# A change to a kernel

A Trainium2 kernel in Tile for eight cores. Each change is traced through the code before it is run; then its result is given, and at the end why.

## The inputs

From the reference program:

~~~python
kernel_name = 'mk_adj_resnorm_d1_adj_512_66fe6e'
~~~

The reference program's inputs, by name, type and shape, before any split over the cores:

~~~text
x: bfloat16 [128, 128, 512]
adj: bfloat16 [128, 128, 128]
L0_gnn_W1: bfloat16 [1024, 512]
L0_gnn_b1: bfloat16 [1024]
L0_gnn_gamma: bfloat16 [1024]
L0_gnn_beta: bfloat16 [1024]
L0_gnn_W2: bfloat16 [512, 1024]
L0_gnn_b2: bfloat16 [512]
~~~

## The kernel

This version passes the check below.

~~~python
import numpy as np
from concourse import bass, mybir
from concourse.libnrt import PhysicalAddress, get_dma_mask_from_physical, logical_to_physical_core_id
N_CORES = 8
G = 16
C = 128
D = 512
HID = 1024
HT = HID // 128
DK = D // 128
GROUPS = [2] * 7 + [1, 1]
SENDS = [(2 * k, 2, 0, 512) for k in range(3)] + [(g, 1, 0, 512) for g in range(6, 15)] + [
    (15, 1, 0, 256), (15, 1, 256, 256)]
N_DRAM = 3
EPS = 1e-5
FLT_MIN = 1.1754943508222875e-38
def input_shard_spec():
    m = ("core_a", "core_b", "hbm")
    return {
        "x": (m, None, None),
        "adj": (m, None, None),
        "L0_gnn_W2": (m, None),
    }
def kernel(tc, ins, outs):
    nc = tc.nc
    bf = mybir.dt.bfloat16
    f32 = mybir.dt.float32
    AF = mybir.ActivationFunctionType
    OP = mybir.AluOpType
    AX = mybir.AxisListType
    ET = mybir.EngineType
    x, adj = ins["x"], ins["adj"]
    w1, w2 = ins["L0_gnn_W1"], ins["L0_gnn_W2"]
    b1, b2 = ins["L0_gnn_b1"], ins["L0_gnn_b2"]
    gamma, beta = ins["L0_gnn_gamma"], ins["L0_gnn_beta"]
    out = outs[0]
    recv_dram = [nc.dram_tensor(f"recv_d{k}", (7, SENDS[k][1], C, D), bf) for k in range(N_DRAM)]
    from contextlib import ExitStack
    with ExitStack() as es:
        P = lambda name, bufs=1: es.enter_context(tc.sbuf_pool(name=name, bufs=bufs))
        const = P("const")
        recvp = P("recvp")
        ap_ = P("ap", 2)
        axp = P("axp", 2)
        rtp = P("rtp", 2)
        r2p = P("r2p", 2)
        xpp = P("xpp", 2)
        tp = P("tp", 3)
        zp = P("zp", 3)
        resp = P("resp", 3)
        smp = P("smp", 3)
        PS = lambda name, bufs: es.enter_context(tc.psum_pool(name=name, bufs=bufs))
        ps_u = PS("ps_u", 2)
        ps_z = PS("ps_z", 2)
        ps_y = PS("ps_y", 1)
        ps_p = PS("ps_p", 2)
        ps_s = PS("ps_s", 1)
        recv = [None] * N_DRAM + [
            recvp.tile([128, 7, SENDS[k][1], SENDS[k][3]], bf, name=f"recv{k}") for k in range(N_DRAM, len(SENDS))
        ]
        xt = const.tile([128, G, D], bf, name="xt")
        adjt = const.tile([128, 4, 512], bf, name="adjt")
        wb = const.tile([128, 4, 128], bf, name="wb")
        w1n = const.tile([128, 8, 512], bf, name="w1n")
        w1T = const.tile([128, 8, 4, 128], bf, name="w1T")
        w2n = const.tile([64, HID], bf, name="w2n")
        vecs = const.tile([24, 128], bf, name="vecs")
        vcol = const.tile([128, 24], f32, name="vcol")
        vcolb = const.tile([128, 24], bf, name="vcolb")
        b2n = const.tile([128, D], bf, name="b2n")
        b2h = const.tile([128, D], bf, name="b2h")
        gall = const.tile([128, 8, 576], bf, name="gall")
        ident = const.tile([128, 128], bf, name="ident")
        ident2 = const.tile([128, 128], bf, name="ident2")
        ones = const.tile([128, 128], bf, name="ones")
        ind = const.tile([128, 4], bf, name="ind")
        epst = const.tile([128, 1], f32, name="epst")
        AT = const.tile([128, G, 128], bf, name="AT")
        def load_adj(q):
            nc.sync.dma_start(out=adjt[:, q, :], in_=adj[4 * q:4 * q + 4].rearrange("g (p i) e -> (g p) (i e)", i=4))
        def load_wb(q0, q1):
            src = adj[:, 0, :].rearrange("(q g) e -> g q e", g=4)[:, q0:q1, :].unsqueeze(1).to_broadcast(
                [4, 32, q1 - q0, 128])
            nc.sync.dma_start(out=wb[:, q0:q1, :], in_=src)
        def load_w1(c):
            nc.sync.dma_start(out=w1n[:, 2 * c:2 * c + 2, :],
                              in_=w1[256 * c:256 * c + 256, :].rearrange("(t p) d -> p t d", p=128))
        def load_x(eng, g0, n):
            eng.dma_start(out=xt[:, g0:g0 + n, :], in_=x[g0:g0 + n].rearrange("g c d -> c g d"))
        es2 = ExitStack()
        es2.enter_context(tc.manual_schedule())
        load_adj(0)
        load_wb(0, 1)
        load_w1(0)
        load_x(nc.sync, 0, 2)
        load_w1(1)
        nc.sync.dma_start(out=w2n[:], in_=w2[:, :])
        load_w1(2)
        load_w1(3)
        load_x(nc.sync, 2, 2)
        load_adj(1)
        load_wb(1, 2)
        nc.sync.dma_start(out=b2n[:], in_=b2[:].unsqueeze(0).to_broadcast([128, D]))
        for q in (2, 3):
            load_adj(q)
            load_wb(q, q + 1)
        nc.vector.memset(ones[:], 1.0)
        nc.gpsimd.affine_select(
            out=ident[:], in_=ones[:], compare_op=OP.is_equal, fill=0.0, base=0,
            pattern=[[-1, 128]], channel_multiplier=1)
        nc.vector.memset(epst[:], EPS)
        for i, v in enumerate((b1, gamma, beta)):
            nc.gpsimd.dma_start(out=vecs[8 * i:8 * i + 8, :], in_=v[:].rearrange("(t p) -> t p", p=128))
        nc.gpsimd.affine_select(
            out=ident2[:], in_=ones[:], compare_op=OP.is_equal, fill=0.0, base=0,
            pattern=[[-1, 128]], channel_multiplier=1)
        nc.gpsimd.tensor_scalar(out=ident2[:], in0=ident2[:], scalar1=2.0, scalar2=None, op0=OP.mult)
        nc.vector.memset(ind[:], 0.0)
        for g in range(4):
            nc.vector.memset(ind[32 * g:32 * g + 32, g:g + 1], 1.0)
        warm = smp.tile([128, 1], f32, name="warm")
        nc.scalar.activation(warm[:], epst[:], AF.Sqrt)
        groups = [list(range(8))]
        shared = [gall[:]] + [r[:] for r in recv if r is not None] + [r[:] for r in recv_dram]
        n_steps = len(GROUPS)
        starts = [sum(GROUPS[:k]) for k in range(n_steps)]
        with tc.collective(replica_groups=groups, shared_outs=shared, sems=1 + len(SENDS)) as cc:
            def a_pre(q):
                H = ap_.tile([128, 4, 128], bf, name="H")
                a = adjt[:, q, :].rearrange("k (i e) -> k i e", i=4)
                nc.vector.tensor_scalar(out=H[:], in0=a, scalar1=0.0, scalar2=None, op0=OP.not_equal)
                prod = ap_.tile([128, 4, 128], bf, name="prod", bufs=1)
                dsum = smp.tile([128, 4], f32, name="dsum")
                for i in range(4):
                    nc.vector.scalar_tensor_tensor(out=prod[:, i, :], in0=a[:, i, :], scalar=0.0, in1=wb[:, q, :],
                                                   op0=OP.not_equal, op1=OP.mult, accum_out=dsum[:, i:i + 1])
                dn = smp.tile([128, 4], f32, name="dn")
                nc.vector.tensor_scalar(out=dn[:], in0=dsum[:], scalar1=FLT_MIN, scalar2=None, op0=OP.max)
                nc.vector.reciprocal(dn[:], dn[:])
                nc.vector.scalar_tensor_tensor(out=dn[:], in0=dsum[:], scalar=0.0, in1=dn[:],
                                               op0=OP.is_gt, op1=OP.mult)
                Hd = ap_.tile([128, 4, 128], bf, name="Hd")
                for i in range(4):
                    nc.vector.tensor_scalar(out=Hd[:, i, :], in0=H[:, i, :], scalar1=dn[:, i:i + 1], scalar2=None,
                                            op0=OP.mult)
                return H, Hd
            def a_t1(H):
                pdeg = ps_s.tile([128, 4], f32, name="sp")
                for i in range(4):
                    nc.tensor.matmul(pdeg[:], lhsT=H[:, i, :], rhs=ind[:], start=(i == 0), stop=(i == 3))
                bi = smp.tile([128, 4], f32, name="bi")
                nc.vector.tensor_scalar(out=bi[:], in0=pdeg[:], scalar1=1.0, scalar2=None, op0=OP.max)
                nc.vector.reciprocal(bi[:], bi[:])
                pT = ps_p.tile([128, 2, 4, 128], bf, name="pp")
                for i in range(4):
                    nc.tensor.transpose(pT[:, 0, i, :], H[:, i, :], ident[:])
                htb = ap_.tile([128, 512], bf, name="htb")
                nc.scalar.copy(htb[:].rearrange("e (k i) -> e i k", i=4), pT[:, 0])
                return pT, htb, bi
            def a_t2(Hd, pT, bi, halves=1):
                for i in range(4):
                    nc.tensor.transpose(pT[:, 1, i, :], Hd[:, i, :], ident[:])
                hts = ap_.tile([128, 512], bf, name="hts")
                w = 4 // halves
                for h in range(halves):
                    gsl = slice(h * w, h * w + w)
                    nc.vector.tensor_tensor(
                        out=hts[:].rearrange("e (g p i) -> e i g p", g=4, i=4)[:, :, gsl],
                        in0=pT[:, 1].rearrange("e i (g p) -> e i g p", g=4)[:, :, gsl],
                        in1=bi[:, gsl].unsqueeze(1).unsqueeze(3).to_broadcast([128, 4, w, 32]), op=OP.mult)
                return hts
            def a_s(q, htb, hts, g0=0, g1=4):
                pS = ps_p.tile([128, g1 - g0, 128], f32, name="pp")
                for g in range(g0, g1):
                    cs = slice(128 * g, 128 * g + 128)
                    nc.tensor.matmul(pS[:, g - g0, :], lhsT=htb[:, cs], rhs=hts[:, cs], start=True, stop=True)
                nc.scalar.copy(AT[:, 4 * q + g0:4 * q + g1, :], pS[:])
            def w1_chunk(c, pool, name, engs):
                pw = pool.tile([128, 2, 4, 128], bf, name=name)
                for t in range(2):
                    for dk in range(DK):
                        nc.tensor.transpose(pw[:, t, dk, :], w1n[:, 2 * c + t, dk * 128:(dk + 1) * 128], ident[:])
                if engs == "a":
                    nc.scalar.copy(w1T[:, 2 * c:2 * c + 2], pw[:])
                else:
                    nc.vector.tensor_copy(w1T[:, 2 * c:2 * c + 2], pw[:])
            def ax_mm(g):
                px = ps_p.tile([128, DK, 128], f32, name="pp")
                for dk in range(DK):
                    nc.tensor.matmul(px[:, dk, :], lhsT=xt[:, g, dk * 128:(dk + 1) * 128],
                                     rhs=AT[:, g, :], start=True, stop=True)
                return px
            def build_ax(g0, n, engs):
                ax = axp.tile([128, DK, n, 128], bf, name="ax")
                for j in range(n):
                    px = ax_mm(g0 + j)
                    if engs[j] == "a":
                        nc.scalar.copy(ax[:, :, j, :], px[:])
                    else:
                        nc.vector.tensor_copy(ax[:, :, j, :], px[:])
                return ax
            H, Hd = a_pre(0)
            pT, htb, bi = a_t1(H)
            w1_chunk(0, ps_u, "pu", "a")
            hts = a_t2(Hd, pT, bi, 2)
            pv = ps_s.tile([128, 24], f32, name="sp")
            nc.tensor.matmul(pv[:], lhsT=vecs[:], rhs=ident[:24, :24], start=True, stop=True)
            nc.vector.tensor_copy(vcol[:], pv[:])
            nc.vector.tensor_copy(vcolb[:], pv[:])
            pg = ps_y.tile([128, 8, 64], bf, name="py")
            for t in range(HT):
                nc.tensor.transpose(pg[:, t, :], w2n[:, t * 128:(t + 1) * 128], ident[:64, :64])
            w2T = const.tile([128, 8, 64], bf, name="w2T")
            nc.vector.tensor_copy(w2T[:], pg[:])
            a_s(0, htb, hts, 0, 2)
            wg = tp.tile([128, 8, 64], f32, name="tt")
            nc.gpsimd.tensor_tensor(out=wg[:], in0=w2T[:],
                                    in1=vcol[:, 8:16].unsqueeze(2).to_broadcast([128, 8, 64]), op=OP.mult)
            ax = build_ax(0, GROUPS[0], "va")
            w1_chunk(1, ps_u, "pu", "v")
            def w2_mid():
                pb = ps_s.tile([128, 2, 64], f32, name="sp")
                for m in range(2):
                    for t in range(HT):
                        nc.tensor.matmul(pb[:, m, :],
                                         lhsT=vcolb[:, 8 * (m + 1) + t:8 * (m + 1) + t + 1].to_broadcast([128, 128]),
                                         rhs=w2T[:, t, :], start=(t == 0), stop=(t == HT - 1))
                gs = const.tile([128, 576], bf, name="gs")
                mean = const.tile([128, 64], f32, name="mean")
                nc.vector.tensor_scalar(out=mean[:], in0=pb[:, 0, :], scalar1=1.0 / HID, scalar2=None, op0=OP.mult)
                nc.vector.tensor_tensor(out=gs[:, 0:512].rearrange("p (t o) -> p t o", t=8), in0=wg[:],
                                        in1=mean[:].unsqueeze(1).to_broadcast([128, 8, 64]), op=OP.subtract)
                nc.vector.tensor_copy(gs[:, 512:576], pb[:, 1, :])
                inc = cc.remote_dma_broadcast_einops(
                    gall[:], gs[:], remote_sem=cc.sems[0], repeat="R p f -> S p R f")
                for g in range(4, G, 4):
                    load_x(nc.gpsimd, g, 4)
                nc.gpsimd.tensor_scalar(out=b2h[:], in0=b2n[:], scalar1=0.5, scalar2=None, op0=OP.mult)
                return inc
            def layer1(k, n, ax, hooks, rT, alt=None, dve=()):
                for t in range(HT):
                    pool, nm = alt if alt and t % 2 else (ps_u, "pu")
                    pu = pool.tile([128, n * 128], f32, name=nm)
                    for dk in range(DK):
                        nc.tensor.matmul(pu[:], lhsT=w1T[:, t, dk, :],
                                         rhs=ax[:, dk].rearrange("p a b -> p (a b)"),
                                         start=(dk == 0), stop=(dk == DK - 1))
                    if t in dve:
                        nc.vector.tensor_scalar(out=rT[:, t, :], in0=pu[:], scalar1=vcol[:, t:t + 1], scalar2=0.0,
                                                op0=OP.add, op1=OP.max)
                    else:
                        nc.scalar.activation(rT[:, t, :], pu[:], AF.Relu, bias=vcol[:, t:t + 1], scale=1.0)
                    if t in hooks:
                        hooks[t]()
                return rT, r2
            def trees_pool(n, rT):
                sl = r2p.tile([128, 2, 2, n * 128], bf, name="sl")
                if n > 1:
                    s1 = r2p.tile([128, 4, n * 128], bf, name="s1")
                    nc.gpsimd.tensor_tensor(out=s1[:], in0=rT[:, 0:4, :], in1=rT[:, 4:8, :], op=OP.add)
                    nc.gpsimd.tensor_tensor(out=sl[:, 0], in0=s1[:, 0:2, :], in1=s1[:, 2:4, :], op=OP.add)
                return sl
            def squares(rT, r2, hs=(0, 1)):
                for h in hs:
                    nc.scalar.activation(r2[:, 4 * h:4 * h + 4, :], rT[:, 4 * h:4 * h + 4, :], AF.Square)
            def trees(n, r2, sl, eng=None):
                eng = eng or nc.vector
                l1 = r2p.tile([128, 4, n * 128], bf, name="l1")
                eng.tensor_tensor(out=l1[:], in0=r2[:, 0:4, :], in1=r2[:, 4:8, :], op=OP.add)
                eng.tensor_tensor(out=sl[:, 1], in0=l1[:, 0:2, :], in1=l1[:, 2:4, :], op=OP.add)
            class Stats:
                def __init__(self, k, apart=False):
                    self.n = n = GROUPS[k]
                    self.st = [None, ps_s.tile([128, n], f32, name="sp")] if apart else \
                        ps_s.tile([128, 2, n], f32, name="sp")
                    if apart:
                        self.st[0] = ps_y.tile([128, n], f32, name="py")
                    else:
                        self.st = [self.st[:, m, :] for m in range(2)]
                    self.rstd = smp.tile([128, n], f32, name="rstd")
                def mm(self, m, src, cnt):
                    for j in range(self.n):
                        for t in range(cnt):
                            nc.tensor.matmul(self.st[m][:, j:j + 1], lhsT=src[:, t, j * 128:(j + 1) * 128],
                                             rhs=ones[:, 0:1], start=(t == 0), stop=(t == cnt - 1))
                def sums(self):
                    ms = smp.tile([128, self.n], f32, name="ms")
                    nc.vector.tensor_scalar(out=ms[:], in0=self.st[0][:, :], scalar1=1.0 / 32, scalar2=None, op0=OP.mult)
                    self.msq = smp.tile([128, self.n], f32, name="msq")
                    nc.vector.tensor_tensor(out=self.msq[:], in0=ms[:], in1=ms[:], op=OP.mult)
                def squares(self):
                    self.var = smp.tile([128, self.n], f32, name="var")
                    for j in range(self.n):
                        nc.vector.tensor_scalar(out=self.var[:, j:j + 1], in0=self.st[1][:, j:j + 1],
                                                scalar1=self.msq[:, j:j + 1], scalar2=0.0,
                                                op0=OP.subtract, op1=OP.max)
                def root(self):
                    nc.scalar.activation(self.var[:], self.var[:], AF.Sqrt, bias=epst[:], scale=1.0 / HID)
                def recip(self):
                    nc.vector.reciprocal(self.rstd[:], self.var[:])
            def stats(k, sl):
                st = Stats(k)
                st.mm(0, sl[:, 0], 2)
                st.mm(1, sl[:, 1], 2)
                st.sums()
                st.squares()
                st.root()
                st.recip()
                return st.rstd
            def z_mm(pz, rT, j, hooks):
                cs = slice(j * 128, (j + 1) * 128)
                for t in range(HT):
                    nc.tensor.matmul(pz[:], lhsT=rT[:, t, cs], rhs=gall[:, :, t * 64:(t + 1) * 64],
                                     start=(t == 0), stop=(t == HT - 1))
                    if (j, t) in hooks:
                        hooks[(j, t)]()
            def z_out(p, pz, rstd, j):
                zs = zp.tile([128, 8, 64], bf, name="zs")
                nc.vector.scalar_tensor_tensor(
                    out=zs[:], in0=pz[:].rearrange("p (a b) -> p a b", b=64), scalar=rstd[:, j:j + 1],
                    in1=gall[:, :, 512:576], op0=OP.mult, op1=OP.add)
                p.zss.append(zs)
            def layer2a(k, rT, rstd, p, hooks):
                for j in range(GROUPS[k]):
                    pz = ps_z.tile([128, D], f32, name="pz")
                    z_mm(pz, rT, j, hooks)
                    z_out(p, pz, rstd, j)
            class LastGraph:
                h = 256
                def __init__(self, k, rT):
                    self.g, self.rT = starts[k], rT
                    self.pzs, self.pys = [], []
                def z(self, i, hooks):
                    self.pzs.append(ps_z.tile([128, self.h], f32, name="pz"))
                    for t in range(HT):
                        nc.tensor.matmul(self.pzs[i][:], lhsT=self.rT[:, t, :],
                                         rhs=gall[:, 4 * i:4 * i + 4, t * 64:(t + 1) * 64],
                                         start=(t == 0), stop=(t == HT - 1))
                        if t in hooks:
                            hooks[t]()
                def pre(self, i):
                    g, h = self.g, self.h
                    self.pys.append(ps_p.tile([128, h], f32, name="pp"))
                    cs = slice(i * h, i * h + h)
                    nc.tensor.matmul(self.pys[i][:], lhsT=AT[:, g, :], rhs=gall[:, 4 * i:4 * i + 4, 512:576],
                                     start=True, stop=False)
                    nc.tensor.matmul(self.pys[i][:], lhsT=ident2[:], rhs=xt[:, g, cs], start=False, stop=False)
                    nc.tensor.matmul(self.pys[i][:], lhsT=ones[0:1, :], rhs=b2n[0:1, cs], start=False, stop=False)
                def zs0(self, rstd):
                    self.zs = zp.tile([128, D], bf, name="zs")
                    nc.vector.tensor_scalar(out=self.zs[:, 0:self.h], in0=self.pzs[0][:], scalar1=rstd[:], scalar2=None,
                                            op0=OP.mult)
                def out(self, rstd):
                    h, pys, pzs, zs = self.h, self.pys, self.pzs, self.zs
                    nc.scalar.activation(zs[:, h:D], pzs[1][:], AF.Copy, scale=rstd[:])
                    bs = smp.tile([128, 2, 6], f32, name="bs2")
                    for i in range(2):
                        nc.tensor.matmul(pys[i][:], lhsT=AT[:, self.g, :], rhs=zs[:, i * h:i * h + h],
                                         start=False, stop=True)
                        nc.vector.bn_stats(out=bs[:, i, :], in_=pys[i][:])
                    mv = smp.tile([128, 2], f32, name="mvl")
                    nc.vector.bn_aggr(out=mv[:], in_=bs[:])
                    sd = smp.tile([128, 1], f32, name="sd")
                    nc.scalar.activation(sd[:], mv[:, 1:2], AF.Sqrt, bias=epst[:])
                    nc.vector.reciprocal(sd[:], sd[:])
                    nm = smp.tile([128, 1], f32, name="nm")
                    nc.vector.scalar_tensor_tensor(out=nm[:], in0=mv[:, 0:1], scalar=-1.0, in1=sd[:],
                                                   op0=OP.mult, op1=OP.mult)
                    res = [resp.tile([128, 1, h], bf, name=f"resh{i}", bufs=1) for i in range(2)]
                    nc.scalar.activation(res[1][:, 0, :], pys[1][:], AF.Identity, bias=nm[:], scale=sd[:])
                    nc.vector.tensor_scalar(out=res[0][:, 0, :], in0=pys[0][:], scalar1=mv[:, 0:1], scalar2=sd[:],
                                            op0=OP.subtract, op1=OP.mult)
                    send(len(SENDS) - 2, res[0][:])
                    send(len(SENDS) - 1, res[1][:])
            class L2b:
                def __init__(self, k):
                    self.k, self.g0, self.n = k, starts[k], GROUPS[k]
                    self.zss, self.xps, self.ts = [], [], []
                    self.mv = smp.tile([128, self.n, 2], f32, name="mv")
                    self.nm = None
                def y(self, j, bn=True):
                    py = ps_y.tile([128, D], f32, name="py")
                    nc.tensor.matmul(py[:], lhsT=AT[:, self.g0 + j, :], rhs=self.zss[j][:].rearrange("p a b -> p (a b)"),
                                     start=True, stop=True)
                    tt = tp.tile([128, D], f32, name="tt")
                    nc.vector.scalar_tensor_tensor(out=tt[:], in0=self.xps[j][:], scalar=2.0, in1=py[:],
                                                   op0=OP.mult, op1=OP.add)
                    self.ts.append(tt)
                    if bn:
                        self.bn(j)
                def bn(self, j):
                    bs = smp.tile([128, 6], f32, name="bs")
                    nc.vector.bn_stats(out=bs[:], in_=self.ts[j][:])
                    nc.vector.bn_aggr(out=self.mv[:, j, :], in_=bs[:])
                def xp(self):
                    for j in range(self.n):
                        xp = xpp.tile([128, D], f32, name=f"xp{j}")
                        nc.gpsimd.tensor_tensor(out=xp[:], in0=xt[:, self.g0 + j, :], in1=b2h[:], op=OP.add)
                        self.xps.append(xp)
                def xpa(self, j):
                    g = self.g0 + j
                    pa = ps_s.tile([128, 1], f32, name="sp")
                    nc.tensor.matmul(pa[:], lhsT=AT[:, g, :], rhs=ones[:, 0:1], start=True, stop=True)
                    ah = smp.tile([128, 1], f32, name="ah")
                    nc.vector.tensor_scalar(out=ah[:], in0=pa[:], scalar1=0.5, scalar2=None, op0=OP.mult)
                    ab = xpp.tile([128, 8, 64], f32, name="ab", bufs=2)
                    nc.scalar.activation(ab[:], gall[:, :, 512:576], AF.Copy, scale=ah[:])
                    xp = xpp.tile([128, D], f32, name=f"xpa{g}", bufs=1)
                    nc.gpsimd.tensor_tensor(out=xp[:], in0=xt[:, g, :], in1=ab[:].rearrange("p a b -> p (a b)"), op=OP.add)
                    nc.gpsimd.tensor_tensor(out=xp[:], in0=xp[:], in1=b2h[:], op=OP.add)
                    self.xps.append(xp)
                def z_act(self, pz, rstd, j):
                    zs = zp.tile([128, 8, 64], bf, name="zs")
                    nc.scalar.activation(zs[:].rearrange("p a b -> p (a b)"), pz[:], AF.Copy, scale=rstd[:, j:j + 1])
                    self.zss.append(zs)
                def root(self, j):
                    self.sd = smp.tile([128, 1], f32, name="sd")
                    nc.scalar.activation(self.sd[:], self.mv[:, j, 1:2], AF.Sqrt, bias=epst[:])
                def norm(self, j):
                    nc.vector.reciprocal(self.sd[:], self.sd[:])
                    self.nm = nm = smp.tile([128, 1], f32, name="nm")
                    nc.vector.scalar_tensor_tensor(out=nm[:], in0=self.mv[:, j, 0:1], scalar=-1.0, in1=self.sd[:],
                                                   op0=OP.mult, op1=OP.mult)
                def res(self, j, eng):
                    if self.nm is None and eng == "a":
                        self.norm(j)
                    elif self.nm is None:
                        nc.vector.reciprocal(self.sd[:], self.sd[:])
                    nm, self.nm = self.nm, None
                    res = resp.tile([128, 1, D], bf, name="res1", bufs=4)
                    if eng == "v":
                        nc.vector.tensor_scalar(out=res[:, 0, :], in0=self.ts[j][:], scalar1=self.mv[:, j, 0:1],
                                                scalar2=self.sd[:], op0=OP.subtract, op1=OP.mult)
                    else:
                        nc.scalar.activation(res[:, 0, :], self.ts[j][:], AF.Identity, bias=nm[:], scale=self.sd[:])
                    send(self.g0 + j - 3, res[:])
                def fin(self):
                    n = self.n
                    sd = smp.tile([128, n], f32, name="sd")
                    nc.scalar.activation(sd[:], self.mv[:, :, 1], AF.Sqrt, bias=epst[:])
                    nc.vector.reciprocal(sd[:], sd[:])
                    nm = smp.tile([128, n], f32, name="nm")
                    nc.vector.scalar_tensor_tensor(out=nm[:], in0=self.mv[:, :, 0], scalar=-1.0, in1=sd[:],
                                                   op0=OP.mult, op1=OP.mult)
                    res = resp.tile([128, n, D], bf, name="res", bufs=2)
                    for j in range(n):
                        nc.scalar.activation(res[:, j, :], self.ts[j][:], AF.Identity, bias=nm[:, j:j + 1],
                                             scale=sd[:, j:j + 1])
                    send(self.k, res[:])
            def send(k, res):
                g0, n, c0, w = SENDS[k]
                sem = cc.sems[1 + k]
                by_rank = out[:, :, c0:c0 + w].rearrange("(r g) c d -> r g c d", g=G)[:, g0:g0 + n]
                for arm in tc.SwitchCoreId([ET.Pool, ET.SP], n=512):
                    rank = arm.logical % 8
                    base = arm.logical - rank
                    node = arm.node_id_4
                    p0 = logical_to_physical_core_id(base, node)
                    if rank != 0:
                        tgt = PhysicalAddress.from_phys(p0, node_id=node)
                        dst = recv[k][:, rank - 1] if recv[k] is not None else \
                            recv_dram[k][rank - 1].rearrange("n c d -> c n d")
                        cc.remote_dma(dst, res, remote_sem=sem, pid=tgt.pnc, routing_id=tgt.rid,
                                      dma_engine_mask=get_dma_mask_from_physical(arm.pa.phys, p0))
                    else:
                        total = sum(
                            bin(get_dma_mask_from_physical(logical_to_physical_core_id(base + r, node), p0)).count("1")
                            for r in range(1, 8))
                        src = recv[k][:] if recv[k] is not None else recv_dram[k][:]
                        cc.wait_inc(sem, total, acquire=[src])
                        if recv[k] is not None and n == 1:
                            nc.sync.dma_start(out=by_rank[1:8, 0].rearrange("r c d -> c r d"), in_=recv[k][:, :, 0, :])
                        else:
                            for r in range(1, 8):
                                if recv[k] is not None:
                                    nc.sync.dma_start(out=by_rank[r].rearrange("n c d -> c n d"), in_=recv[k][:, r - 1])
                                else:
                                    nc.sync.dma_start(out=by_rank[r], in_=recv_dram[k][r - 1])
                        nc.sync.dma_start(out=by_rank[0].rearrange("n c d -> c n d"), in_=res)
            state = {}
            inc = w2_mid()
            es2.close()
            tc.no_sync_barrier()
            prev, pend = None, None
            last = n_steps - 1
            def add(hk, key, fn):
                old = hk.get(key)
                hk[key] = (lambda: (old(), fn())) if old else fn
            def pre(q):
                state["H"] = a_pre(q)
            def tr(q):
                H, Hd = state["H"]
                pT, htb, bi = a_t1(H)
                state["hh"] = (htb, a_t2(Hd, pT, bi))
            for k in range(5):
                n = GROUPS[k]
                hk = {}
                nxt = L2b(k - 1) if k > 0 else None
                if k == 0:
                    add(hk, 0, lambda: w1_chunk(2, ps_z, "pz", "a"))
                    add(hk, 2, lambda: w1_chunk(3, ps_z, "pz", "v"))
                    add(hk, 4, lambda: a_s(0, htb, hts, 2, 4))
                else:
                    add(hk, 1, nxt.xp)
                if pend is not None:
                    add(hk, 0, lambda p=pend: p.y(0))
                    add(hk, 2, lambda p=pend: p.y(1))
                    add(hk, 7, lambda p=pend: p.fin())
                if k in (0, 2, 4):
                    add(hk, 5, lambda q=k // 2 + 1: pre(q))
                if k == 1:
                    add(hk, 1, lambda: tr(1))
                    add(hk, 6, lambda: a_s(1, *state["hh"]))
                if k == 3:
                    add(hk, 3, lambda q=(k + 1) // 2: a_s(q, *state["hh"]))
                rT = rtp.tile([128, HT, n * 128], bf, name="rT")
                r2 = r2p.tile([128, HT, n * 128], bf, name="r2")
                layer1(k, n, ax, hk, rT)
                if k == 0:
                    cc.wait_inc(cc.sems[0], inc, acquire=[gall[:]])
                if prev is not None:
                    rstd = stats(k - 1, prev[1])
                ax = build_ax(starts[k + 1], GROUPS[k + 1], "vv")
                squares(rT, r2)
                sl = trees_pool(n, rT)
                hz = {}
                if k in (2, 4):
                    add(hz, (0, 3), lambda q=k // 2 + 1: tr(q))
                if prev is None:
                    trees(n, r2, sl)
                else:
                    add(hz, (1, 2), lambda: trees(n, r2, sl))
                    layer2a(k - 1, prev[0], rstd, nxt, hz)
                    pend = nxt
                prev = (rT, sl, r2)
            tc.no_sync_barrier()
            with tc.manual_schedule():
                p6, p7 = L2b(6), L2b(7)
                for k in (5, 6):
                    n = GROUPS[k]
                    rT = rtp.tile([128, HT, n * 128], bf, name="rT")
                    r2 = r2p.tile([128, HT, n * 128], bf, name="r2")
                    nxt = L2b(k - 1)
                    st = Stats(k - 1)
                    def stat(st=st, sl=prev[1]):
                        st.mm(0, sl[:, 0], 2)
                        st.mm(1, sl[:, 1], 2)
                        st.sums()
                        st.squares()
                    hk = {}
                    add(hk, 0, stat)
                    add(hk, 1, lambda: (st.root(), pend.y(0), st.recip(), nxt.xp()))
                    add(hk, 3, lambda: (pend.root(0), pend.y(1, False), pend.res(0, "v"), pend.bn(1)))
                    if k == 5:
                        add(hk, 4, lambda: a_s(3, *state["hh"]))
                    layer1(k, n, ax, hk, rT)
                    pend.root(1)
                    pend.res(1, "a")
                    sl = trees_pool(n, rT)
                    ax = build_ax(starts[k + 1], GROUPS[k + 1], "vv")
                    squares(rT, r2)
                    hz = {}
                    if k == 5:
                        add(hz, (0, 4), lambda: p6.xpa(0))
                        add(hz, (1, 2), lambda: trees(n, r2, sl))
                    else:
                        l16 = r2p.tile([128, 4, 256], bf, name="l1")
                        nc.gpsimd.tensor_tensor(out=l16[:], in0=r2[:, 0:4, :], in1=r2[:, 4:8, :], op=OP.add)
                        add(hz, (0, 4), lambda: p6.xpa(1))
                        add(hz, (1, 4), lambda: (nxt.y(0), nxt.root(0)))
                    layer2a(k - 1, prev[0], st.rstd, nxt, hz)
                    pend = nxt
                    prev = (rT, sl, r2)
                p5 = pend
                rT6, sl6, r26 = prev
                p5.res(0, "v")
                p7.xpa(0)
                rT7 = rtp.tile([128, HT, 128], bf, name="rT")
                r27 = r2p.tile([128, HT, 128], bf, name="r2")
                hk = {}
                add(hk, 2, lambda: p5.y(1))
                add(hk, 5, lambda: p5.root(1))
                layer1(7, 1, ax, hk, rT7, (ps_p, "pp"))
                px8 = ax_mm(15)
                pz = ps_z.tile([128, D], f32, name="pz")
                st6 = Stats(6, True)
                def rest6():
                    st6.mm(1, l16, 4)
                    st6.squares()
                    st6.root()
                z_mm(pz, rT6, 0, {(0, 1): lambda: (st6.mm(0, sl6[:, 0], 2), st6.sums()), (0, 3): rest6})
                squares(rT7, r27, (0,))
                st6.recip()
                p6.z_act(pz, st6.rstd, 0)
                squares(rT7, r27, (1,))
                p5.res(1, "v")
                ax8 = axp.tile([128, DK, 1, 128], bf, name="ax")
                nc.vector.tensor_copy(ax8[:, :, 0, :], px8[:])
                pz = ps_z.tile([128, D], f32, name="pz")
                hz = {}
                add(hz, (1, 2), lambda: p6.y(0))
                def do7():
                    state["st7"] = st = Stats(7)
                    st.mm(0, rT7, HT)
                    st.mm(1, r27, HT)
                    st.sums()
                    st.squares()
                add(hz, (1, 6), do7)
                z_mm(pz, rT6, 1, hz)
                st7 = state["st7"]
                p6.z_act(pz, st6.rstd, 1)
                p6.root(0)
                st7.root()
                p6.res(0, "a")
                st7.recip()
                pz = ps_z.tile([128, D], f32, name="pz")
                z_mm(pz, rT7, 0, {(0, 3): lambda: p6.y(1)})
                p7.z_act(pz, st7.rstd, 0)
                p6.root(1)
                p6.res(1, "v")
                rT8 = rtp.tile([128, HT, 128], bf, name="rT")
                r28 = r2p.tile([128, HT, 128], bf, name="r2")
                hk = {}
                lg = LastGraph(8, rT8)
                add(hk, 1, lambda: lg.pre(0))
                add(hk, 3, lambda: p7.y(0))
                add(hk, 5, lambda: lg.pre(1))
                layer1(8, 1, ax8, hk, rT8, (ps_z, "pz"))
                for hs in (slice(0, 6), slice(6, 8)):
                    nc.vector.tensor_tensor(out=r28[:, hs, :], in0=rT8[:, hs, :], in1=rT8[:, hs, :], op=OP.mult)
                p7.root(0)
                st8 = Stats(8, True)
                def sums8():
                    st8.mm(0, rT8, HT)
                    st8.sums()
                    p7.norm(0)
                def rest8():
                    st8.mm(1, r28, HT)
                    st8.squares()
                    st8.root()
                    p7.res(0, "a")
                    st8.recip()
                lg.z(0, {2: sums8, 4: rest8})
                lg.zs0(st8.rstd)
                lg.z(1, {})
                lg.out(st8.rstd)
~~~

## The check

Each version is built for the chip and then run in the instruction-level simulator with its race detector on. The run must end, and the outputs must be finite and agree with the reference within bounds. A version can fail by a data race, a semaphore race, a deadlock, NaN or inf, wrong values, a read of memory that it has not written, or a refusal by the build. The simulator fills memory that was never written with NaN and refuses most reads of bytes that still belong to an earlier tile. Tile gives a tile its slot at its first write; tiles of one tag take their slots in the order in which the code first writes them, while other ready work may be reordered; a deadlock over slots is found when the kernel is built.

## Change 1, to the kernel above

~~~diff
--- before.py
+++ after.py
@@ -253,13 +253,13 @@
                     if t in hooks:
                         hooks[t]()
                 return rT, r2
-            def trees_pool(n, rT):
+            def trees_pool(n, rT, both=True):
                 sl = r2p.tile([128, 2, 2, n * 128], bf, name="sl")
-                if n > 1:
-                    s1 = r2p.tile([128, 4, n * 128], bf, name="s1")
-                    nc.gpsimd.tensor_tensor(out=s1[:], in0=rT[:, 0:4, :], in1=rT[:, 4:8, :], op=OP.add)
+                s1 = r2p.tile([128, 4, n * 128], bf, name="s1")
+                nc.gpsimd.tensor_tensor(out=s1[:], in0=rT[:, 0:4, :], in1=rT[:, 4:8, :], op=OP.add)
+                if both:
                     nc.gpsimd.tensor_tensor(out=sl[:, 0], in0=s1[:, 0:2, :], in1=s1[:, 2:4, :], op=OP.add)
-                return sl
+                return sl, s1
             def squares(rT, r2, hs=(0, 1)):
                 for h in hs:
                     nc.scalar.activation(r2[:, 4 * h:4 * h + 4, :], rT[:, 4 * h:4 * h + 4, :], AF.Square)
@@ -492,6 +492,7 @@
                 H, Hd = state["H"]
                 pT, htb, bi = a_t1(H)
                 state["hh"] = (htb, a_t2(Hd, pT, bi))
+            p6, p7 = L2b(6), L2b(7)
             for k in range(5):
                 n = GROUPS[k]
                 hk = {}
@@ -522,8 +523,11 @@
                     rstd = stats(k - 1, prev[1])
                 ax = build_ax(starts[k + 1], GROUPS[k + 1], "vv")
                 squares(rT, r2)
-                sl = trees_pool(n, rT)
+                sl, _ = trees_pool(n, rT)
                 hz = {}
+                if k in (1, 2, 3):
+                    p, j = ((p6, 0), (p6, 1), (p7, 0))[k - 1]
+                    p.xpa(j)
                 if k in (2, 4):
                     add(hz, (0, 3), lambda q=k // 2 + 1: tr(q))
                 if prev is None:
@@ -535,7 +539,6 @@
                 prev = (rT, sl, r2)
             tc.no_sync_barrier()
             with tc.manual_schedule():
-                p6, p7 = L2b(6), L2b(7)
                 for k in (5, 6):
                     n = GROUPS[k]
                     rT = rtp.tile([128, HT, n * 128], bf, name="rT")
@@ -548,25 +551,24 @@
                         st.sums()
                         st.squares()
                     hk = {}
-                    add(hk, 0, stat)
-                    add(hk, 1, lambda: (st.root(), pend.y(0), st.recip(), nxt.xp()))
-                    add(hk, 3, lambda: (pend.root(0), pend.y(1, False), pend.res(0, "v"), pend.bn(1)))
+                    add(hk, 0, nxt.xp)
+                    add(hk, 1, lambda: pend.y(0))
+                    add(hk, 2, stat)
+                    add(hk, 3, lambda: (st.root(), pend.root(0), pend.y(1, False), st.recip(), pend.res(0, "v"),
+                                        pend.bn(1)))
                     if k == 5:
                         add(hk, 4, lambda: a_s(3, *state["hh"]))
                     layer1(k, n, ax, hk, rT)
+                    sl, s1 = trees_pool(n, rT, False)
                     pend.root(1)
                     pend.res(1, "a")
-                    sl = trees_pool(n, rT)
+                    nc.gpsimd.tensor_tensor(out=sl[:, 0], in0=s1[:, 0:2, :], in1=s1[:, 2:4, :], op=OP.add)
                     ax = build_ax(starts[k + 1], GROUPS[k + 1], "vv")
                     squares(rT, r2)
                     hz = {}
                     if k == 5:
-                        add(hz, (0, 4), lambda: p6.xpa(0))
                         add(hz, (1, 2), lambda: trees(n, r2, sl))
                     else:
-                        l16 = r2p.tile([128, 4, 256], bf, name="l1")
-                        nc.gpsimd.tensor_tensor(out=l16[:], in0=r2[:, 0:4, :], in1=r2[:, 4:8, :], op=OP.add)
-                        add(hz, (0, 4), lambda: p6.xpa(1))
                         add(hz, (1, 4), lambda: (nxt.y(0), nxt.root(0)))
                     layer2a(k - 1, prev[0], st.rstd, nxt, hz)
                     pend = nxt
@@ -574,7 +576,8 @@
                 p5 = pend
                 rT6, sl6, r26 = prev
                 p5.res(0, "v")
-                p7.xpa(0)
+                l16 = r2p.tile([128, 4, 256], bf, name="l1")
+                nc.vector.tensor_tensor(out=l16[:], in0=r26[:, 0:4, :], in1=r26[:, 4:8, :], op=OP.add)
                 rT7 = rtp.tile([128, HT, 128], bf, name="rT")
                 r27 = r2p.tile([128, HT, 128], bf, name="r2")
                 hk = {}
~~~

### Trace

1. The hunks in order.
 (a) `trees_pool` gains `both=True`, always makes `s1`, and returns `(sl, s1)`; pool r2p, tags "sl" and "s1".
 (b) `p6, p7 = L2b(6), L2b(7)` moves before `for k in range(5)`; smp tag "mv".
 (c) In the k loop, `sl, _ = trees_pool(n, rT)`, and at k = 1, 2, 3 the calls `p6.xpa(0)`, `p6.xpa(1)`, `p7.xpa(0)`; tags "sp", "ah", "ab", "xpa12", "xpa13", "xpa14"; reads of AT, xt, gall, b2h, ones.
 (d) The old creation of p6 and p7 is removed.
 (e) For k = 5, 6 the hooks are reordered: `nxt.xp` at 0, `pend.y(0)` at 1, `stat` at 2, and the rest at 3.
 (f) `trees_pool(n, rT, False)` comes before `pend.root(1)`, with the second tree add written out after `pend.res(1, "a")`.
 (g) The `xpa` hooks and the GpSimd `l16` leave the loop.
 (h) `p7.xpa(0)` is replaced by `l16` on VectorE, reading `r26`.

2. Hunk (a). The callers are `sl, _ = trees_pool(n, rT)` for k = 0..4 and `sl, s1 = trees_pool(n, rT, False)` for k = 5, 6. All have n = 2, since GROUPS is seven 2s and then 1, 1. The dropped test `n > 1` was true for each of them. With `both=False` the half `sl[:, 0]` is written by the new explicit line, from the same `s1`, with the same slices. Both operands are bf16 SBUF tiles, legal for GpSimd. Closed.

3. Hunk (b). Does early construction take a slot? `L2b.__init__` only calls `smp.tile([128, self.n, 2], f32, name="mv")` and sets lists. A slot is taken at the first write, which is `bn_aggr(out=self.mv[:, j, :])` in `bn`, reached for p6 through `p6.y(0)` near the end. The earlier groups' "mv" tiles are first written before it. No slot is held. `self.xps` starts empty, so p6's list gets xpa(0), then xpa(1), and `y(j)` indexes it in that order. Closed.

4. Hunk (c), the operands of `xpa`. `starts[6]` = 12 and `starts[7]` = 14. At k = 1, `p6.xpa(0)` has g = 12; at k = 2, `p6.xpa(1)` has g = 13; at k = 3, `p7.xpa(0)` has g = 14. First instruction: `nc.tensor.matmul(pa[:], lhsT=AT[:, g, :], rhs=ones[:, 0:1], start=True, stop=True)`. Who has written AT[:, 12, :] by then?

5. The only writer of AT is `nc.scalar.copy(AT[:, 4 * q + g0:4 * q + g1, :], pS[:])` in `a_s`. Its calls, by hand:
 - `a_s(0, htb, hts, 0, 2)` before the loop: AT 0..1.
 - k = 0, hook 4: `a_s(0, htb, hts, 2, 4)`: AT 2..3.
 - k = 1, hook 6: `a_s(1, *state["hh"])`: AT 4..7.
 - k = 3, hook 3: q = (3 + 1) // 2 = 2: AT 8..11.
 - k = 5, hook 4: `a_s(3, *state["hh"])`: AT 12..15.
 When `p6.xpa(0)` is written at k = 1, AT holds 0..7. At k = 2 it still holds 0..7, and AT 13 is read. At k = 3 it holds 0..11, and AT 14 is read. None of the three reads has an earlier writer.

6. Could scheduling save it? The k = 0..4 part lies outside `manual_schedule`, so ready work may be reordered. But dependencies follow the code order: the read of AT 12 precedes its write in the code, so the later copy depends on the read as write-after-read, not the reverse. The data for q = 3 does not exist then either: `pre(3)` comes at k = 4 (4 // 2 + 1 = 3) and `tr(3)` in layer2a at k = 4. The `tc.no_sync_barrier()` also stands between the loop and k = 5. So every schedule reads unwritten bytes.

7. Was AT filled elsewhere, by a memset? The memsets printed are on `ones`, `epst` and `ind`. `AT = const.tile([128, G, 128], bf, name="AT")` sits in the bufs = 1 pool const under its own tag, so no earlier tile's data lies there. The bytes were never written and hold the simulator's NaN. In the kernel before the change, xpa(0) ran at hook (0, 4) of layer2a in k = 5, after `a_s(3)` in layer1's hook 4, so the move is what removes the writer.

8. Where the bad value goes: pa into `ah`, `ah` as the scale of the activation that writes `ab`, `ab` into `xp`, then `tt` in `p6.y` and `p7.y`, and the output of graphs 12 to 14. The other operands of xpa are ready: gall is waited for at k = 0 by `cc.wait_inc(cc.sems[0], inc, acquire=[gall[:]])`, and xt 12..15 and b2h are written in `w2_mid`.

9. Slots of the moved xpa. "sp" has one buffer in ps_s; at k = 1 its prior user is `stats(0)`, whose last reader is in `st.squares()`, ahead in the code; pa is read at once by `ah`. "ab" has two buffers, and each is consumed by the next GpSimd add. Each "xpa{g}" tag has one tile. No cycle is formed, so the build reaches the run.

10. Hunks (e) and (f). `stat` at hook 2 precedes `st.root()` at hook 3, and `st.recip()` follows root. `layer2a` reads `st.rstd` after layer1. `nxt.xp` at hook 0 writes `xp0`, `xp1` (bufs 2) while pend's pair is still to be read by y(0) and y(1): two slots hold both generations. `pend.root(0)` precedes `pend.res(0, "v")`, and the second root follows it, so `self.sd` is right. Closed.

11. Hunks (g) and (h). `r26` is bound by `rT6, sl6, r26 = prev` one line above, and holds the k = 6 squares. `l16` is read in `rest6` later. VectorE reads and writes bf16 SBUF here, which is legal. Pool sizes are unchanged. Closed.

12. Weighing. Certain on every schedule: the matmul in `p6.xpa(0)` at k = 1 takes AT[:, 12, :] before any instruction has written it, followed by the same fault for 13 and 14. NaN might be the form in which it is reported. The forecast is a failure by a read of never-written memory.

Verdict before the run: it reads memory that it has not written, or goes out of bounds (chance of passing: 3 in 100).

### Result

The version read memory that it had not written, or went out of bounds.

~~~text
concourse.bass_interp.WorkerFailure: Worker process crashed during simulation: 1 (exit code 1), 2 (exit code 1), 3 (exit code 1), 4 (exit code 1), 5 (exit code 1), 6 (exit code 1), 7 (exit code 1), 8 (exit code 1)
Worker 1 raised RuntimeError: Attempt to read data for sbuf tensor AT_170 (id: 34) accessed memory that's uninitialized
(The other workers' errors are in this exception's `raised`, and on stderr.)
~~~

## Why change 1 failed

Another version passed the same check. Against the failing version:

~~~diff
--- before.py
+++ after.py
@@ -507,13 +507,13 @@
                     add(hk, 0, lambda p=pend: p.y(0))
                     add(hk, 2, lambda p=pend: p.y(1))
                     add(hk, 7, lambda p=pend: p.fin())
-                if k in (0, 2, 4):
-                    add(hk, 5, lambda q=k // 2 + 1: pre(q))
+                if k in (0, 2, 3):
+                    add(hk, 5, lambda q=max(k, 1): pre(q))
                 if k == 1:
                     add(hk, 1, lambda: tr(1))
                     add(hk, 6, lambda: a_s(1, *state["hh"]))
-                if k == 3:
-                    add(hk, 3, lambda q=(k + 1) // 2: a_s(q, *state["hh"]))
+                if k in (3, 4):
+                    add(hk, 3, lambda q=k - 1: a_s(q, *state["hh"]))
                 rT = rtp.tile([128, HT, n * 128], bf, name="rT")
                 r2 = r2p.tile([128, HT, n * 128], bf, name="r2")
                 layer1(k, n, ax, hk, rT)
@@ -525,11 +525,11 @@
                 squares(rT, r2)
                 sl, _ = trees_pool(n, rT)
                 hz = {}
-                if k in (1, 2, 3):
-                    p, j = ((p6, 0), (p6, 1), (p7, 0))[k - 1]
-                    p.xpa(j)
-                if k in (2, 4):
-                    add(hz, (0, 3), lambda q=k // 2 + 1: tr(q))
+                if k == 4:
+                    p6.xpa(0)
+                    p6.xpa(1)
+                if k in (2, 3):
+                    add(hz, (0, 3), lambda q=k: tr(q))
                 if prev is None:
                     trees(n, r2, sl)
                 else:
@@ -556,8 +556,6 @@
                     add(hk, 2, stat)
                     add(hk, 3, lambda: (st.root(), pend.root(0), pend.y(1, False), st.recip(), pend.res(0, "v"),
                                         pend.bn(1)))
-                    if k == 5:
-                        add(hk, 4, lambda: a_s(3, *state["hh"]))
                     layer1(k, n, ax, hk, rT)
                     sl, s1 = trees_pool(n, rT, False)
                     pend.root(1)
@@ -567,6 +565,7 @@
                     squares(rT, r2)
                     hz = {}
                     if k == 5:
+                        p7.xpa(0)
                         add(hz, (1, 2), lambda: trees(n, r2, sl))
                     else:
                         add(hz, (1, 4), lambda: (nxt.y(0), nxt.root(0)))
~~~

The rule is in the code: `xpa` opens with `nc.tensor.matmul(pa[:], lhsT=AT[:, g, :], rhs=ones[:, 0:1], start=True, stop=True)`, and `AT` is written only by the copy in `a_s`. Change 1 calls `xpa` at k = 1, 2, 3 with g = 12, 13, 14. By then `a_s(0, ...)` and `a_s(1, ...)`, and at k = 3 also `a_s(2, ...)`, have filled at most slices 0 to 11. Slices 12 to 15 come from `a_s(3, *state["hh"])` at k = 5, so no schedule can supply them.

The message names `AT_170` but not the instruction. The first read is likely `p6.xpa(0)` at k = 1, because the three `xpa` calls are the only reads of `AT` ahead of its writer.

The repair is a cure. `pre(3)` and `tr(3)` move to k = 3, and `q=k - 1` gives `a_s(3)` at hook 3 of k = 4. The k = 5 call is removed. `p6.xpa(0)` and `p6.xpa(1)` follow `layer1` at k = 4, and `p7.xpa(0)` goes to k = 5.

A chip would be harmed too (not run): the code has not computed these adjacency slices, so the row sums for graphs 12 to 14 would come from whatever the SBUF held.

The trace in hindsight. Step 5 decided it by listing every `a_s` call beside the three reads. Step 6 closed the escape through reordering. The forecast was right and so was its cause.

One false detail, in step 11: `r26` is "bound by `rT6, sl6, r26 = prev` one line above". The `nc.vector.tensor_tensor` that reads it stands three lines below that binding, after `p5.res(0, "v")` and the `l16` tile call. The ordering claim still holds.

Recounted and correct: `starts[6]` = 12, `starts[7]` = 14, the filled ranges 0..7 and 0..11, n = 2 for k = 0 to 6.

The result settles step 9's claim that the build reaches the run. The `l16` and hook moves of steps 10 and 11 remain in the passing version, so they are sound there.

To carry over. When a precomputation is moved to an earlier loop trip, list every writer call of each slice it reads, with its index at each trip, and confirm that the slice's writer stands before the new read.
